# A change to a kernel

A Trainium2 kernel in raw Bass. Each change is traced through the code before it is run; then its result is given, and at the end why.

## The inputs

From the reference program:

~~~python
kernel_name = 'mk_recurrent_d1_jaxref_r4_b70172'
_drawn_inputs = setup_inputs
def setup_inputs(seed: int=0):
    np.random.seed(seed)
    _w = jnp.asarray
    def _L0_attn_setup():
        import jax, jax.numpy as jnp
        import numpy as np
        NUM_HEADS = 16
        key = jax.random.key(seed)
        ks = jax.random.split(key, 11)
        B, S, D = (4, 256, 256)
        M = 128
        hd = D // NUM_HEADS
        s = 0.02
        return {'x': jax.random.normal(ks[0], (B, S, D), jnp.float32), 'Wq': jax.random.normal(ks[1], (D, D), jnp.float32) * s, 'bq': jax.random.normal(ks[2], (D,), jnp.float32) * s, 'Wk': jax.random.normal(ks[3], (D, D), jnp.float32) * s, 'bk': jax.random.normal(ks[4], (D,), jnp.float32) * s, 'Wv': jax.random.normal(ks[5], (D, D), jnp.float32) * s, 'bv': jax.random.normal(ks[6], (D,), jnp.float32) * s, 'Wo': jax.random.normal(ks[7], (D, D), jnp.float32) * s, 'bo': jax.random.normal(ks[8], (D,), jnp.float32) * s, 'rel_k': jax.random.normal(ks[9], (2 * M + 1, hd), jnp.float32), 'rel_v': jax.random.normal(ks[10], (2 * M + 1, hd), jnp.float32)}
    _L0_attn_in = _L0_attn_setup()
    def _L0_ffn_setup():
        import jax, jax.numpy as jnp
        import numpy as np
        D = 256
        H = 1024
        E = 8
        B, N = (2, 512)
        key = jax.random.key(seed)
        ks = jax.random.split(key, 5)
        x = jax.random.normal(ks[0], (B, N, D), dtype=jnp.float32)
        W1 = jax.random.normal(ks[1], (E, D, H), dtype=jnp.float32) / np.sqrt(D)
        W2 = jax.random.normal(ks[2], (E, H, D), dtype=jnp.float32) / np.sqrt(H)
        Wg = jax.random.normal(ks[3], (D, E), dtype=jnp.float32) / np.sqrt(D)
        bg = jax.random.normal(ks[4], (E,), dtype=jnp.float32) * 0.01
        return {'x': x, 'W1': W1, 'W2': W2, 'Wg': Wg, 'bg': bg}
    _L0_ffn_in = _L0_ffn_setup()
    _d = {'L0_attn_x': _L0_attn_in['x'], 'L0_attn_Wq': _L0_attn_in['Wq'], 'L0_attn_bq': _L0_attn_in['bq'], 'L0_attn_Wk': _L0_attn_in['Wk'], 'L0_attn_bk': _L0_attn_in['bk'], 'L0_attn_Wv': _L0_attn_in['Wv'], 'L0_attn_bv': _L0_attn_in['bv'], 'L0_attn_Wo': _L0_attn_in['Wo'], 'L0_attn_bo': _L0_attn_in['bo'], 'L0_attn_rel_k': _L0_attn_in['rel_k'], 'L0_attn_rel_v': _L0_attn_in['rel_v'], 'L0_ffn_W1': _L0_ffn_in['W1'], 'L0_ffn_W2': _L0_ffn_in['W2'], 'L0_ffn_Wg': _L0_ffn_in['Wg'], 'L0_ffn_bg': _L0_ffn_in['bg']}
    _x0 = _d['L0_attn_x']
    _d['L0_attn_x'] = jax.random.normal(jax.random.fold_in(jax.random.key(seed), 1), (2, 2048, 256), dtype=_x0.dtype)
    del _x0
    return _d
def setup_inputs(seed=0):
    import zlib
    import numpy as np
    out = dict(_drawn_inputs(seed))
    spreads = {}
    factors = {'L0_attn_Wq': 4.998,
     'L0_attn_bq': 8.0,
     'L0_attn_Wk': 8.0,
     'L0_attn_bk': 64.0,
     'L0_attn_Wv': 8.0,
     'L0_attn_bv': 25.07,
     'L0_attn_bo': 7.984,
     'L0_attn_rel_k': 4.4,
     'L0_ffn_bg': 7.518}
    for name, (base, spread) in spreads.items():
        noise = np.random.default_rng([zlib.crc32(name.encode()), seed]).standard_normal(out[name].shape)
        drawn = base * np.exp(spread * noise) if base else spread * noise
        out[name] = jnp.asarray(drawn.astype(out[name].dtype))
    for name, factor in factors.items():
        out[name] = (out[name] * factor).astype(out[name].dtype)
    return out
~~~

## The kernel

This version passes the check below. Parts that the changes do not touch are left out, as marked.

~~~python
from contextlib import ExitStack
import concourse.bass as bass
from concourse import mybir
F32 = mybir.dt.float32
BF16 = mybir.dt.bfloat16
I32 = mybir.dt.int32
ALU = mybir.AluOpType
ACT = mybir.ActivationFunctionType
AX_X = mybir.AxisListType.X
P = 128
B, S, D = 2, 2048, 256
HEADS, HD = 16, 16
NBH = HEADS * B
NB = S // P
TILES = B * S // P
DC = D // P
M = 128
NE, FF = 8, 1024
FC = FF // P
XT = TILES + NE
# ... lines 21 to 24 left out
KTERM = (0, 1, 2, 0, 1, 0)
ROWS = len(QTERM) * HD
SHIFTS = 6
# ... lines 28 to 34 stand in the diff
LAG_T = 18
def order(s):
    return s // CH + CH * (s % CH)
def band_blocks(i):
    return [j for j in (i - 1, i, i + 1) if 0 <= j < NB]
# ... lines 40 to 47 left out
def wait(eng, sem, value):
    if not (isinstance(value, int) and value <= 0):
        eng.wait_ge(sem, value)
def chain(eng, sem):
    count = [0]
# ... lines 53 to 57 left out
def project(nc, io, dram, con, x_all, lg_all):
    with ExitStack() as ctx:
        def sb(name, shape, dt):
            return ctx.enter_context(nc.sbuf_tensor(name, shape, dt))
        def sem(name):
            return ctx.enter_context(nc.semaphore(name))
# ... lines 64 to 82 left out
        zeros = sb("zeros", [P, D], F32)
        tp = [ctx.enter_context(nc.psum_tensor(f"tp{i}", [P, 512], F32)) for i in range(2)]
        pq = [ctx.enter_context(nc.psum_tensor(f"pq{i}", [P, 512], F32)) for i in range(2)]
        pv = [ctx.enter_context(nc.psum_tensor(f"pv{i}", [P, 512], F32)) for i in range(2)]
# ... lines 87 to 93 left out
        pads_out = sem("pads_out")
# ... lines 95 to 113 left out
        with nc.Block() as block:
            @block.sync
            def _(sp):
# ... lines 117 to 122 left out
                for k, name in enumerate(("bq", "bk")):
                    sp.dma_start(bqk[:, k, :], io[name]).then_inc(w_in, 16)
                sp.dma_start(bvg[:, 0:D], io["bv"].partition_broadcast(P)).then_inc(w_in, 16)
# ... lines 126 to 135 stand in the diff
                for slot in range(len(KTERM)):
                    sp.dma_start(con["rel_k"][slot * HD:(slot + 1) * HD, :], rk_terms[:, KTERM[slot], :]).then_inc(rk_out, 16)
                with sp.Fori(0, CHUNKS // 2) as pair_i:
                    c0 = pair_i * 2
                    for half in range(2):
                        for u in range(4):
                            sp.wait_ge(split_done, c0 * 4 + half * 4 + u + 1)
                            tab = dram["q_stack"] if u < 2 else dram["k_stack"]
                            which = QTERM if u < 2 else KTERM
                            for slot in range(len(which)):
                                dst = tab[HALF * (u % 2):HALF * (u % 2 + 1), slot * HD:(slot + 1) * HD, bass.ds(c0 * 4 * P + half * 4 * P, 4 * P)]
                                sp.dma_start(dst, terms[u][:, which[slot], :]).then_inc(stacked[u], 16)
                for u in range(4):
                    sp.wait_ge(stacked[u], 16 * 6 * CHUNKS)
                sp.wait_ge(vg_evac, TILES)
# ... lines 151 to 157 stand in the diff
                pool.memset(zeros[:, :], 0.0).then_inc(zero_set, 1)
                pool.memset(con["ident"][:, :], 0.0).then_inc(ident_set, 1)
                pool.memset(con["ident_bf"][:, :], 0.0).then_inc(ident_set, 1)
                pool.wait_ge(ident_set, 2)
                for m in (con["ident"], con["ident_bf"]):
                    pool.affine_select(out=m[:, :], in_=m[:, :], compare_op=ALU.not_equal, fill=1.0, base=0,
                                       pattern=[[-1, P]], channel_multiplier=1).then_inc(ident_set, 1)
            @block.vector
            def _(dve):
                link = chain(dve, norm_link)
                dve.wait_ge(rk_in, 16)
                nc.vector.tensor_copy(rk_ext[:, P:P + 2 * M + 1], rkT[:, :])
                nc.vector.tensor_copy(rk_ext[:, 0:P], rkT[:, 0:1].to_broadcast([HD, P]))
                link(nc.vector.tensor_copy(rk_ext[:, P + 2 * M + 1:WIN], rkT[:, 2 * M:2 * M + 1].to_broadcast([HD, WIN - P - 2 * M - 1])))
# ... lines 172 to 198 left out
                def chunk(c, half, c_first):
                    for k in range(4):
# ... lines 201 to 203 left out
                        nc.vector.tensor_scalar(xr[half][:, k, :], x_all[:, t, :], mean[:, bass.ds(t, 1)], rstd[:, bass.ds(t, 1)],
                                                ALU.subtract, ALU.mult).then_inc(xn_ready, 1)
# ... lines 206 to 225 left out
                with dve.Fori(1, CHUNKS // 2) as pair_i:
                    c0 = pair_i * 2
# ... lines 228 to 230 left out
            def _(act):
# ... lines 232 to 250 left out
                with act.Fori(1, CHUNKS // 2) as pair_i:
                    c0 = pair_i * 2
# ... lines 253 to 255 left out
            def _(pe):
                pe.wait_ge(ident_set, 4)
                pe.wait_ge(w_in, 16 * 8)
                def chunk(c, half, c_first):
                    for k in range(4):
                        pe.wait_ge(xn_ready, c * 4 + k + 1)
                        wait(pe, xT_evac, c * 4 + k - 1)
                        for d in range(DC):
                            mm = nc.tensor.transpose(tp[k % 2][:, d * P:(d + 1) * P], xr[half][:, k, d * P:(d + 1) * P], con["ident"][:, :])
                        mm.then_inc(tr_mm, 1)
                    pe.wait_ge(xT_evac, c * 4 + 4)
                    for u in range(4):
                        w = wq if u < 2 else wk
                        wait(pe, qk_evac, c * 4 + u - 1)
                        for d in range(DC):
                            mm = nc.tensor.matmul(pq[u % 2][:, :], w[:, d, (u % 2) * P:(u % 2 + 1) * P], xT[half][:, d, :],
                                                  start=(d == 0), stop=(d == DC - 1))
                        mm.then_inc(qk_mm, 1)
                    for k in range(4):
                        wait(pe, vg_evac, c * 4 + k - 1)
                        for d in range(DC):
                            mm = nc.tensor.matmul(pv[k % 2][:, 0:D + NE], xT[half][:, d, k * P:(k + 1) * P], wvg[:, d, :],
# ... lines 278 to 281 left out
                with pe.Fori(1, CHUNKS // 2) as pair_i:
                    c0 = pair_i * 2
                    chunk(c0, 0, False)
                    chunk(c0 + 1, 1, False)
def route(nc, dram, con, x_all, lg_all, pos_i, expert_i):
    with ExitStack() as ctx:
        def sb(name, shape, dt):
            return ctx.enter_context(nc.sbuf_tensor(name, shape, dt))
        def sem(name):
            return ctx.enter_context(nc.semaphore(name))
# ... lines 292 to 295 left out
        before = sb("before", [P, P], BF16)
# ... lines 297 to 303 left out
        base = sb("base", [P, TILES, NE], F32)
# ... lines 305 to 319 left out
        with nc.Block() as block:
            @block.gpsimd
            def _(pool):
# ... lines 323 to 326 left out
                pool.affine_select(out=before[:, :], in_=before[:, :], compare_op=ALU.is_gt, fill=0.0, base=0,
                                   pattern=[[1, P]], channel_multiplier=-1).then_inc(tri_set, 1)
# ... lines 329 to 387 left out
def attend(nc, io, dram, con, attn):
    with ExitStack() as ctx:
        def sb(name, shape, dt):
            return ctx.enter_context(nc.sbuf_tensor(name, shape, dt))
        def sem(name):
            return ctx.enter_context(nc.semaphore(name))
        def two(name, shape, dt):
            return [sb(f"{name}{i}", shape, dt) for i in range(2)]
        q_front = two("q_front", [ROWS, S], BF16)
        k_front = two("k_front", [ROWS, S], BF16)
        q_back = two("q_back", [ALLROWS, S], BF16)
        k_left = two("k_left", [ALLROWS, S], BF16)
# ... lines 400 to 408 stand in the diff
        v_near = two("v_near", [P, NB, 32], F32)
        rv_ends = sb("rv_ends", [P, 2, HD], F32)
        rv_win = sb("rv_win", [P, CH, 32], F32)
        part = two("part", [P, NB, 3, CH], F32)
        lm = sb("lm", [P, CH, 3], F32)
        rmax = two("rmax", [P, NB], F32)
        negm = two("negm", [P, NB], F32)
        rel_ends = two("rel_ends", [P, NB, 3], F32)
        sh = sb("sh", [P, CH, 2], F32)
        shb = two("shb", [P, CH, SHIFTS], BF16)
        outT = sb("outT", [P, CW], F32)
        rden = sb("rden", [P, NB], F32)
        zero = sb("zero", [P, CH, 2], F32)
# ... lines 422 to 430 stand in the diff
        qf_in = [sem(f"qf_in{i}") for i in range(2)]
        kf_in = [sem(f"kf_in{i}") for i in range(2)]
# ... lines 433 to 437 left out
        r_mm = sem("r_mm")
        r_evac = sem("r_evac")
# ... lines 440 to 447 left out
        rows_copied = sem("rows_copied")
        band_exp = sem("band_exp")
        prob_out = [sem(f"prob_out{r}") for r in range(4)]
        win_in = [sem(f"win_in{i}") for i in range(2)]
        st_mm = sem("st_mm")
        exp_done = sem("exp_done")
        pv_done = sem("pv_done")
        bandT_mm = sem("bandT_mm")
# ... lines 456 to 461 stand in the diff
        den_ready = sem("den_ready")
        norm_done = sem("norm_done")
        class Step:
            def __init__(self, hb, off):
                self.dn, self.s = divmod(off, NB)
                self.hb = hb
                self.par = self.dn % 2
                self.head = hb + self.dn // 2
                self.n = hb * 2 + self.dn
                self.r, self.g = divmod(self.s, CH)
                self.valid = not isinstance(hb, int) or 0 <= self.n < NBH
            def count(self, per, more):
                return self.sum(2 * per, self.dn * per + more)
            def count2(self, per, more):
                return self.sum(per, self.dn // 2 * per + more)
            def sum(self, per, more):
                return self.hb * per + more if more else (self.hb - 1) * per + per
# ... lines 479 to 493 left out
        with nc.Block() as block:
            @block.sync
            def _(sp):
                sp.dma_start(rv_ends[:, 0, :], io["rel_v"][0, :].partition_broadcast(P)).then_inc(const_in, 16)
                sp.dma_start(rv_ends[:, 1, :], io["rel_v"][2 * M, :].partition_broadcast(P)).then_inc(const_in, 16)
                sp.wait_ge(const_set, 1)
                sp.dma_start(rv_win[:, 0, 0:HD], io["rel_v"][0, :].partition_broadcast(P)).then_inc(const_in, 16)
# ... lines 501 to 507 stand in the diff
                        if x.valid:
                            wait(sp, s1_mm, x.count(64, -64))
                            sp.dma_start(q_front[x.par][:, :], pair_rows(q_tab, x)).then_inc(qf_in[x.par], 16)
                            sp.dma_start(k_front[x.par][:, :], pair_rows(k_tab, x)).then_inc(kf_in[x.par], 16)
                    if off % NB == 2:
                        x = Step(hb, off)
                        if x.valid:
                            wait(sp, st_mm, x.count(64, -64))
# ... lines 516 to 518 left out
                            wait(sp, v_built, x.count(1, 0))
# ... lines 520 to 522 left out
                    x = Step(hb, off + LAG_R - 3)
                    r = x.r
                    if x.valid:
                        sp.wait_ge(r_evac, x.count(16, 4 * r + 4))
                        wait(sp, rel_in[x.par][r], x.count2(32 if r in (0, 3) else 16, 0))
                        sp.dma_start(dram["rel"][x.par, 4 * r:4 * r + 4].rearrange("s p w -> p s w"), rel[r % 2][:, :, :]).then_inc(rel_out[r], 16)
                    y = Step(hb, off - 5)
# ... lines 530 to 536 stand in the diff
                        wait(sp, bandT_mm, x.count(16, 4 * r + 4 - 32))
                        wait(sp, prob_out[r], x.count(16, -16))
                        s0, s1 = 4 * r + (r == 0), 4 * r + 4 - (r == 3)
                        sp.dma_start(band[x.par][:, s0:s1, :], sheared(dram["rel"], x.par, s0, s1 - s0, WIN, WIN - 1, P, BAND)).then_inc(rel_in[x.par][r], 16)
                        if r == 0:
                            sp.dma_start(band[x.par][:, 0, P:BAND], sheared(dram["rel"], x.par, 0, 1, WIN, WIN - 1, 2 * P, BAND - P)[:, 0, :]).then_inc(rel_in[x.par][r], 16)
                        if r == 3:
                            sp.dma_start(band[x.par][:, NB - 1, 0:BAND - P], sheared(dram["rel"], x.par, NB - 1, 1, WIN, WIN - 1, P, BAND - P)[:, 0, :]).then_inc(rel_in[x.par][r], 16)
                    z = Step(hb, off - 13)
# ... lines 546 to 552 stand in the diff
                def sheared(t, par, s, count, width, step_p, first, length):
                    return bass.AP(tensor=t.tensor, offset=t.offset + (par * NB + s) * P * width + first,
                                   ap=[[step_p, P], [P * width, count], [1, length]])
                loop(sp, step)
            @block.gpsimd
            def _(pool):
                pool.memset(rv_win[:, :, :], 0.0).then_inc(const_set, 1)
                pool.memset(zero[:, :, :], 0.0).then_inc(const_set, 1)
                for p in range(2):
                    pool.memset(rel_ends[p][:, :, :], 0.0).then_inc(const_set, 1)
                    pool.memset(part[p][:, :, :, :], LOWEST).then_inc(const_set, 1)
                    pool.memset(band[p][:, 0, 0:P], 0.0).then_inc(const_set, 1)
                    pool.memset(band[p][:, NB - 1, BAND - P:BAND], 0.0).then_inc(const_set, 1)
# ... lines 566 to 572 stand in the diff
                def step(hb, off):
                    x = Step(hb, off + LAG_R - 3)
# ... lines 575 to 580 stand in the diff
                        k = y.count(20, 5 * y.r)
                        four = slice(4 * y.r, 4 * y.r + 4)
                        t = shb[y.r % 2][:, :, :].rearrange("p g (k t) -> p g k t", k=2)
                        pool.wait_ge(negm_ready, g + 1)
                        wait(pool, rows_tp, y.count(4, y.r - 1))
# ... lines 586 to 597 left out
                    z = Step(hb, off)
                    if off % NB == 4 and z.valid:
                        pool.wait_ge(v_in, z.count(16, 16))
                        wait(pool, band_pv, z.count(4, -4))
                        for k in range(2):
                            nc.gpsimd.tensor_tensor(v_far[k][z.par][:, :, 0:HD], v_raw[:, :, :],
                                                    rv_ends[:, k, :].unsqueeze(1).to_broadcast([P, NB, HD]), ALU.add)
                        nc.gpsimd.tensor_copy(v_near[z.par][:, :, 0:HD], v_raw[:, :, :]).then_inc(v_built, 1)
# ... lines 606 to 612 stand in the diff
                    a = Step(hb, off)
                    t = Step(hb, off - LAG_T)
                    x = Step(hb, off + LAG_R)
                    w = Step(hb, off - LAG_T - 1)
                    i = order(a.s)
                    if t.valid and t.s == 0:
                        pe.wait_ge(back_in[t.par], t.count2(48, 48))
                        pe.wait_ge(rows_copied, t.count(4, 4))
                    for u in range(CH):
                        if a.valid:
# ... lines 623 to 625 left out
                            wait(pe, s1_used, a.count(64, 4 * a.s + u - 1))
                            nc.tensor.matmul(ps1[u % 2][:, :], q_front[a.par][:, i * P:(i + 1) * P], k_front[a.par][:, u * CW:(u + 1) * CW],
                                             start=True, stop=True).then_inc(s1_mm, 1)
                        if t.valid:
                            wait(pe, exp_done, t.count(64, 4 * t.s + u - 1))
                            for right, c0, c1 in far_pieces(t.s, u):
                                k = (k_right if right else k_left)[t.par]
                                mm = nc.tensor.matmul(pst[u % 2][:, c0:c1], k[:, t.s * P:(t.s + 1) * P], q_back[t.par][:, u * CW + c0:u * CW + c1],
                                                      start=True, stop=True)
                            mm.then_inc(st_mm, 1)
# ... lines 636 to 650 stand in the diff
                    if w.valid:
                        if w.s == 0:
                            pe.wait_ge(v_built, w.count(1, 1))
                            wait(pe, out_evac, w.count(1, 0))
                        pe.wait_ge(exp_done, w.count(64, 4 * w.s + 4))
                        for nth in range(2):
                            for g in range(CH):
                                pieces = far_pieces(w.s, g)
                                if nth < len(pieces):
                                    right, c0, c1 = pieces[nth]
                                    mm = nc.tensor.matmul(pout[32 * g:32 * g + 32, c0:c1], v_far[right][w.par][:, w.s, :], far_T[w.s % 2][:, g, c0:c1],
# ... lines 662 to 707 stand in the diff
            def _(dve):
                for p in range(2):
                    nc.vector.memset(k_left[p][ROWS:ALLROWS, :], 0.0).then_inc(shift_set, 1)
                    nc.vector.memset(k_right[p][ROWS:ALLROWS, :], 1.0).then_inc(shift_set, 1)
                dve.wait_ge(shift_set, 4)
# ... lines 713 to 722 stand in the diff
                        for u in range(CH):
                            dve.wait_ge(s1_mm, a.count(64, 4 * a.s + u + 1))
# ... lines 725 to 728 left out
                            for kind, sel in pieces:
                                src = ps1[u % 2][:, (sel[0] - CH * u) * P:(sel[-1] + 1 - CH * u) * P]
                                best = part[a.par][:, a.s, kind, u:u + 1]
                                if kind == 2:
                                    b = sel[0] - i + 1
                                    dst = band[a.par][:, a.s, b * P:(b + len(sel)) * P]
                                    ins = nc.vector.tensor_tensor_reduce(dst, src, dst, 1.0, LOWEST, ALU.add, ALU.max, best)
# ... lines 736 to 741 stand in the diff
                            dve.wait_ge(s1_used, a.count(64, 16 * a.r + 16))
                            nc.vector.tensor_reduce(lm[:, :, :], part[a.par][:, four, :, :], AX_X, ALU.max).then_inc(max_link, 1)
# ... lines 744 to 747 left out
                            wait(dve, shift_ready, a.count(4, a.r + 1 - 8))
                            nc.vector.tensor_reduce(rmax[a.par][:, four], lm[:, :, :], AX_X, ALU.max).then_inc(max_link, 1)
                            dve.wait_ge(max_link, k + 3)
                            wait(dve, band_exp, a.count(16, 4 * a.r + 4 - 32))
# ... lines 752 to 758 stand in the diff
                        dve.wait_ge(den_ready, o.count(1, 1))
                        dst = attn[:, o.n, :, :].rearrange("p (g r) d -> p r g d", g=CH)
# ... lines 761 to 772 stand in the diff
                def step(hb, off):
                    e = Step(hb, off - LAG_T - 1 - NB)
                    if e.s == 0 and e.valid:
                        act.wait_ge(band_pv, e.count(4, 4))
                        nc.scalar.activation(outT[:, :], pout[:, :], ACT.Copy).then_inc(out_evac, 1)
# ... lines 778 to 790 stand in the diff
                        wait(act, pv_done, t.count(16, t.s - 1))
                        for u in range(CH):
                            act.wait_ge(st_mm, t.count(64, 4 * t.s + u + 1))
# ... lines 794 to 805 stand in the diff
                            bl = band_blocks(order(s))
# ... lines 807 to 819 stand in the diff
        def sb(name, shape, dt):
            return ctx.enter_context(nc.sbuf_tensor(name, shape, dt))
        def sem(name):
            return ctx.enter_context(nc.semaphore(name))
        def two(name, shape, dt):
            return [sb(f"{name}{i}", shape, dt) for i in range(2)]
        w1 = sb("w1", [P, NE, DC, FF], F32)
        w2 = sb("w2", [P, NE, FC, D], F32)
        xs = two("xs", [P, D], F32)
        xsT = two("xsT", [P, DC, P], F32)
        hid = two("hid", [P, FF], F32)
        hT = two("hT", [P, FC, P], F32)
        ys = two("ys", [P, D], F32)
        px = ctx.enter_context(nc.psum_tensor("px", [P, 512], F32))
        ph = [ctx.enter_context(nc.psum_tensor(f"ph{i}", [P, 512], F32)) for i in range(2)]
        pt = [ctx.enter_context(nc.psum_tensor(f"pt{i}", [P, 512], F32)) for i in range(2)]
        py = ctx.enter_context(nc.psum_tensor("py", [P, 512], F32))
# ... lines 837 to 848 left out
        with nc.Block() as block:
            @block.sync
            def _(sp):
                for h in range(2):
                    sp.dma_start(xs[h][:, :], dram["xs"][h * P:(h + 1) * P, :]).then_inc(xs_in[h], 16)
# ... lines 854 to 857 left out
                def tile(T, h, more):
                    if more:
                        sp.wait_ge(x_tp, T + 1)
                        sp.dma_start(xs[h][:, :], dram["xs"][bass.ds((T + 2) * P, P), :]).then_inc(xs_in[h], 16)
                    sp.wait_ge(y_evac, T + 1)
                    sp.dma_start(dram["ys"][bass.ds(T * P, P), :], ys[h][:, :]).then_inc(y_out[h], 16)
# ... lines 864 to 869 left out
                for h in range(2):
                    sp.wait_ge(y_out[h], 16 * XT // 2)
            @block.tensor
            def _(pe):
                def hidden(T, T0, h, e):
                    pe.wait_ge(xs_in[h], T0 * 8 + 16)
                    wait(pe, x_evac, T)
                    for d in range(DC):
                        mm = nc.tensor.transpose(px[:, d * P:(d + 1) * P], xs[h][:, d * P:(d + 1) * P], con["ident"][:, :])
                    mm.then_inc(x_tp, 1)
                    pe.wait_ge(x_evac, T + 1)
                    for half in range(2):
                        wait(pe, gelu_done, T * 2 + half - 1)
                        for d in range(DC):
                            mm = nc.tensor.matmul(ph[half][:, :], xsT[h][:, d, :], w1[:, e, d, half * 512:(half + 1) * 512],
                                                  start=(d == 0), stop=(d == DC - 1))
                        mm.then_inc(h_mm, 1)
                def output(T, h, e):
                    for half in range(2):
                        pe.wait_ge(gelu_done, T * 2 + half + 1)
                        wait(pe, hT_evac, T * 2 + half - 1)
                        for k in range(4):
                            j = half * 4 + k
                            mm = nc.tensor.transpose(pt[half][:, k * P:(k + 1) * P], hid[h][:, j * P:(j + 1) * P], con["ident"][:, :])
                        mm.then_inc(h_tp, 1)
                    wait(pe, y_evac, T)
                    for j in range(FC):
                        if j % 4 == 0:
                            pe.wait_ge(hT_evac, T * 2 + j // 4 + 1)
                        mm = nc.tensor.matmul(py[:, 0:D], hT[h][:, j, :], w2[:, e, j, :], start=(j == 0), stop=(j == FC - 1))
# ... lines 900 to 943 left out
def finish(nc, io, dram, con, attn, pos_i, out):
    with ExitStack() as ctx:
        def sb(name, shape, dt):
            return ctx.enter_context(nc.sbuf_tensor(name, shape, dt))
        def sem(name):
            return ctx.enter_context(nc.semaphore(name))
        def two(name, shape, dt):
            return [sb(f"{name}{i}", shape, dt) for i in range(2)]
# ... lines 952 to 959 left out
        pa = [ctx.enter_context(nc.psum_tensor(f"pa{i}", [P, 512], F32)) for i in range(2)]
        po = [ctx.enter_context(nc.psum_tensor(f"po{i}", [P, 512], F32)) for i in range(2)]
# ... lines 962 to 974 left out
        with nc.Block() as block:
# ... lines 976 to 1000 left out
            def _(pe):
                pe.wait_ge(wo_in, 32)
                with pe.Fori(0, TILES // 2) as pair_i:
                    t0 = pair_i * 2
                    for h in range(2):
                        t = t0 + h
                        pe.wait_ge(at_ready, t + 1)
                        for d in range(DC):
                            mm = nc.tensor.transpose(pa[h][:, d * P:(d + 1) * P], at[h][:, d * P:(d + 1) * P], con["ident"][:, :])
                        mm.then_inc(a_tp, 1)
                        pe.wait_ge(a_evac, t + 1)
                        for d in range(DC):
                            mm = nc.tensor.matmul(po[h][:, 0:D], aT[h][:, d, :], wo[:, d, :], start=(d == 0), stop=(d == DC - 1))
                        mm.then_inc(o_mm, 1)
            @block.scalar
            def _(act):
                act.wait_ge(y_ld, 16 * TILES)
                def tile(t, h):
                    wait(act, res_ready, t - 1)
                    act.wait_ge(a_tp, t + 1)
                    nc.scalar.activation(aT[h][:, :, :], pa[h][:, 0:D].rearrange("p (c m) -> p c m", c=DC), ACT.Copy).then_inc(a_evac, 1)
# ... lines 1022 to 1029 left out
            def _(dve):
                dve.wait_ge(wo_in, 32)
                def tile(t, t0, h):
                    wait(dve, a_tp, t - 1)
# ... lines 1034 to 1041 left out
                    nc.vector.tensor_tensor(res[h][:, :], res[h][:, :], gate[h][:, :], ALU.mult).then_inc(link_sem, 1)
# ... lines 1043 to 1051 left out
def build(nc, io, out):
    def scratch(name, shape, dt):
        return nc.dram_tensor(name, shape, dt, kind="Internal").ap()
    dram = dict(
        q_stack=scratch("q_stack", [HEADS, ROWS, B * S], BF16),
# ... lines 1057 to 1063 stand in the diff
    with ExitStack() as ctx:
        def sb(name, shape, dt):
            return ctx.enter_context(nc.sbuf_tensor(name, shape, dt))
        con = dict(ident=sb("ident", [P, P], F32), ident_bf=sb("ident_bf", [P, P], BF16), rel_k=sb("rel_k", [ROWS, WIN], BF16))
        pos_i = sb("pos_i", [P, TILES], I32)
        expert_i = sb("expert_i", [P, XT], I32)
        with ExitStack() as early:
            x_all = early.enter_context(nc.sbuf_tensor("x_all", [P, TILES, D], F32))
            lg_all = early.enter_context(nc.sbuf_tensor("lg_all", [P, TILES, NE], F32))
            project(nc, io, dram, con, x_all, lg_all)
            route(nc, dram, con, x_all, lg_all, pos_i, expert_i)
        attn = sb("attn", [P, NBH, NB, HD], F32)
        attend(nc, io, dram, con, attn)
        experts(nc, io, dram, con, expert_i)
# ... lines 1078 to 1102 left out
~~~

## The check

Each version is built for the chip and then run in the instruction-level simulator with its race detector on. The run must end, and the outputs must be finite and agree with the reference within bounds. A version can fail by a data race, a semaphore race, a deadlock, NaN or inf, wrong values, a read of memory that it has not written, or a refusal by the build. The simulator fills memory that was never written with NaN and refuses most reads of bytes that still belong to an earlier tile. The race detector takes semaphore waits and drains, with what follows from them, as order. Queue order serves between TensorE's matmuls and transposes, except in the row-tile case below; on another engine it does not order a compute instruction's write after an earlier compute instruction's read, whatever the distance. It also counts as data races, when nothing orders them, two engines on one PSUM bank and 32-partition quadrant, reads included; two matmuls from different row tiles of one tiling mode into one bank and quadrant; and two Pool instructions in which different Q7 cores both read or both write the same 16 partitions, the cores being counted from each operand's start partition. A wait on an engine's compute instruction covers its earlier compute instructions. Most reads of SBUF or PSUM bytes last written under another tensor's name are refused, padding included.

## Change 1, to the kernel above

~~~diff
--- before.py
+++ after.py
@@ -28,7 +28,7 @@
 ALLROWS = ROWS + SHIFTS
 BAND = 3 * P
 WIN = 4 * P
-PADW = BAND + 2 * P
+NEARW = 2 * M
 CH = 4
 CW = S // CH
 LAG_R = 14
@@ -126,10 +126,6 @@
                 sp.dma_start(bvg[:, D:D + NE], io["bg"].partition_broadcast(P)).then_inc(w_in, 16)
                 sp.dma_start(rkT[:, :], io["rel_kT"]).then_inc(rk_in, 16)
                 sp.wait_ge(zero_set, 1)
-                for p in range(2):
-                    for s in range(NB):
-                        sp.dma_start(dram["band_p"][p, s, :, 0:P], zeros[:, 0:P]).then_inc(pads_out, 16)
-                        sp.dma_start(dram["band_p"][p, s, :, P + BAND:PADW], zeros[:, 0:P]).then_inc(pads_out, 16)
                 for t in range(XT):
                     sp.dma_start(dram["xs"][t * P:(t + 1) * P, :], zeros[:, :]).then_inc(pads_out, 16)
                 sp.wait_ge(rk_split, 3)
@@ -151,7 +147,7 @@
                 for n in range(NBH):
                     sp.dma_start(dram["v"][n], v_all[:, n // 2, NB * (n % 2):NB * (n % 2 + 1), :]).then_inc(v_out, 16)
                 sp.wait_ge(v_out, 16 * NBH)
-                sp.wait_ge(pads_out, 16 * (4 * NB + XT))
+                sp.wait_ge(pads_out, 16 * XT)
                 sp.wait_ge(rk_out, 16 * len(KTERM))
             @block.gpsimd
             def _(pool):
@@ -400,9 +396,11 @@
         k_right = two("k_right", [ALLROWS, S], BF16)
         rel = two("rel", [P, CH, WIN], F32)
         band = two("band", [P, NB, BAND], F32)
-        pwin = two("pwin", [P, CH, WIN], F32)
-        band_T = sb("band_T", [P, CH, BAND], F32)
-        pwin_T = sb("pwin_T", [P, CH, WIN], F32)
+        pwin = two("pwin", [P, CH, NEARW], F32)
+        band_T = two("band_T", [P, CH, BAND], F32)
+        pwin_T = two("pwin_T", [P, CH, NEARW], F32)
+        clip_T = sb("clip_T", [P, CH, 2, P], F32)
+        clip_mask = sb("clip_mask", [P, 2, P], F32)
         far_T = two("far_T", [P, CH, CW], F32)
         v_raw = sb("v_raw", [P, NB, HD], F32)
         v_far = [two(f"v_far{k}", [P, NB, 32], F32) for k in range(2)]
@@ -422,9 +420,11 @@
         ps1 = [ctx.enter_context(nc.psum_tensor(f"ps1_{i}", [P, 512], F32)) for i in range(2)]
         pst = [ctx.enter_context(nc.psum_tensor(f"pst{i}", [P, 512], F32)) for i in range(2)]
         pout = ctx.enter_context(nc.psum_tensor("pout", [P, 512], F32))
-        pta = ctx.enter_context(nc.psum_tensor("pta", [P, 512], F32))
-        ptd = ctx.enter_context(nc.psum_tensor("ptd", [P, 512], F32))
-        prow = ctx.enter_context(nc.psum_tensor("prow", [P, 1024], BF16))
+        prel = ctx.enter_context(nc.psum_tensor("prel", [P, 512], F32))
+        pband = ctx.enter_context(nc.psum_tensor("pband", [P, 512], F32))
+        psmall = ctx.enter_context(nc.psum_tensor("psmall", [P, 512], F32))
+        pnear = psmall[:, 0:NEARW]
+        prow = psmall[0:SHIFTS, NEARW:512].bitcast(BF16)
         const_in = sem("const_in")
         const_set = sem("const_set")
         shift_set = sem("shift_set")
@@ -456,6 +456,7 @@
         bandT_evac = sem("bandT_evac")
         winT_mm = sem("winT_mm")
         winT_evac = sem("winT_evac")
+        clip_ready = sem("clip_ready")
         band_pv = sem("band_pv")
         out_evac = sem("out_evac")
         back_mm = sem("back_mm")
@@ -501,7 +502,7 @@
                 sp.dma_start(rv_win[:, 1, 0:HD], io["rel_v"][0:M, :]).then_inc(const_in, 16)
                 sp.dma_start(rv_win[:, 2, 0:HD], io["rel_v"][M:2 * M, :]).then_inc(const_in, 16)
                 sp.dma_start(rv_win[:, 3, 0:HD], io["rel_v"][2 * M, :].partition_broadcast(P)).then_inc(const_in, 16)
-                sp.wait_ge(const_set, 16)
+                sp.wait_ge(const_set, 19)
                 def step(hb, off):
                     if off % NB == 0:
                         x = Step(hb, off + NB)
@@ -530,7 +531,7 @@
                     if y.valid:
                         sp.wait_ge(band_exp, y.count(16, 4 * y.r + 4))
                         wait(sp, win_in[y.r % 2], y.count(32, 16 * (y.r // 2 + 1) - 32))
-                        sp.dma_start(dram["band_p"][y.par, 4 * y.r:4 * y.r + 4, :, P:P + BAND].rearrange("s p w -> p s w"),
+                        sp.dma_start(dram["band_p"][y.par, 4 * y.r:4 * y.r + 4].rearrange("s p w -> p s w"),
                                      band[y.par][:, 4 * y.r:4 * y.r + 4, :]).then_inc(prob_out[y.r], 16)
                     if x.valid:
                         sp.wait_ge(rel_out[r], x.count(16, 16))
@@ -546,7 +547,7 @@
                     if z.valid:
                         sp.wait_ge(prob_out[z.r], z.count(16, 16))
                         wait(sp, winT_mm, z.count(16, 4 * z.r + 4 - 8))
-                        sp.dma_start(pwin[z.r % 2][:, :, :], sheared(dram["band_p"], z.par, 4 * z.r, 4, PADW, PADW + 1, 0, WIN)).then_inc(win_in[z.r % 2], 16)
+                        sp.dma_start(pwin[z.r % 2][:, :, :], sheared(dram["band_p"], z.par, 4 * z.r, 4, BAND, BAND + 1, 0, NEARW)).then_inc(win_in[z.r % 2], 16)
                 q_tab, k_tab, v_tab = dram["q_stack"], dram["k_stack"], dram["v"]
                 def pair_rows(t, x):
                     return t[x.head, :, x.par * S:(x.par + 1) * S]
@@ -566,7 +567,13 @@
                     for v in (v_far[0][p], v_far[1][p], v_near[p]):
                         pool.memset(v[:, :, HD:HD + 1], 1.0)
                         pool.memset(v[:, :, HD + 1:32], 0.0).then_inc(const_set, 1)
-                pool.wait_ge(const_set, 16)
+                pool.memset(clip_mask[:, :, :], 1.0).then_inc(const_set, 1)
+                pool.wait_ge(const_set, 17)
+                pool.affine_select(out=clip_mask[:, 0, :], in_=clip_mask[:, 0, :], compare_op=ALU.is_gt, fill=0.0, base=0,
+                                   pattern=[[1, P]], channel_multiplier=-1).then_inc(const_set, 1)
+                pool.affine_select(out=clip_mask[:, 1, :], in_=clip_mask[:, 1, :], compare_op=ALU.is_ge, fill=0.0, base=0,
+                                   pattern=[[-1, P]], channel_multiplier=1).then_inc(const_set, 1)
+                pool.wait_ge(const_set, 19)
                 pool.wait_ge(const_in, 16 * 6)
                 def copied(dst, src):
                     return nc.gpsimd.tensor_tensor(dst, src, zero[:, :, :], ALU.add)
@@ -575,6 +582,16 @@
                     if off % CH == 1 and x.valid:
                         pool.wait_ge(r_evac, x.count(16, 4 * x.r + 4))
                         copied(rel_ends[x.par][:, 4 * x.r:4 * x.r + 4, 0:2], rel[x.r % 2][:, :, 0:WIN:WIN - 1]).then_inc(ends_done, 1)
+                    w = Step(hb, off - LAG_T - 1)
+                    if w.valid:
+                        bi = order(w.s)
+                        k0, k1 = int(bi == 0), 2 - int(bi == NB - 1)
+                        pool.wait_ge(bandT_evac, w.count(16, w.s + 1))
+                        if w.g == 0:
+                            wait(pool, band_pv, w.count(4, w.r))
+                        nc.gpsimd.tensor_tensor(clip_T[:, w.g, k0:k1, :],
+                                                band_T[w.r % 2][:, w.g, :].rearrange("p (b c) -> p b c", b=3)[:, 2 * k0:2 * k1 - 1:2, :],
+                                                clip_mask[:, k0:k1, :], ALU.mult).then_inc(clip_ready, 1)
                     y = Step(hb, off - 3)
                     if off % CH == 3 and y.valid:
                         g = y.count(4, y.r)
@@ -606,7 +623,7 @@
                 loop(pool, step)
             @block.tensor
             def _(pe):
-                pe.wait_ge(const_set, 16)
+                pe.wait_ge(const_set, 19)
                 pe.wait_ge(shift_set, 8)
                 pe.wait_ge(const_in, 16 * 6)
                 def step(hb, off):
@@ -636,15 +653,17 @@
                         if u == 1 and x.valid:
                             if x.s == 0:
                                 pe.wait_ge(qf_in[x.par], x.count2(16, 16))
-                            if t.valid or (isinstance(hb, int) and off - LAG_T >= 0):
-                                wait(pe, bandT_evac, t.count(16, t.s))
                             wait(pe, r_evac, x.count(16, x.s))
+                            if t.s == 2:
+                                wait(pe, norm_done, t.count(1, 0))
                             xi = order(x.s)
-                            nc.tensor.matmul(pta[:, :], q_front[x.par][:, xi * P:(xi + 1) * P], con["rel_k"][:, :], start=True, stop=True).then_inc(r_mm, 1)
+                            nc.tensor.matmul(prel[:, :], q_front[x.par][:, xi * P:(xi + 1) * P], con["rel_k"][:, :], start=True, stop=True).then_inc(r_mm, 1)
                     y = Step(hb, off - 5)
                     if off % CH == 1 and y.valid:
                         pe.wait_ge(shift_ready, y.count(4, y.r + 1))
                         wait(pe, rows_copied, y.count(4, y.r))
+                        if w.valid:
+                            wait(pe, winT_evac, w.count(16, w.s + 1))
                         for g in range(CH):
                             mm = nc.tensor.transpose(prow[0:SHIFTS, g * P:(g + 1) * P], shb[y.r % 2][:, g, :], con["ident_bf"][:, :])
                         mm.then_inc(rows_tp, 1)
@@ -662,46 +681,47 @@
                                                           start=(w.s == 0 and nth == 0), stop=False, skip_group_check=True)
                         mm.then_inc(pv_done, 1)
                         if w.g == CH - 1:
-                            pe.wait_ge(bandT_evac, w.count(16, 4 * w.r + 4))
+                            pe.wait_ge(clip_ready, w.count(16, 4 * w.r + 4))
                             pe.wait_ge(winT_evac, w.count(16, 4 * w.r + 4))
                             for b in range(3):
                                 for g in range(CH):
                                     j = CH * g + w.r + b - 1
                                     if 0 <= j < NB:
                                         nc.tensor.matmul(pout[32 * g:32 * g + 32, w.r * P:(w.r + 1) * P], v_near[w.par][:, j, :],
-                                                         band_T[:, g, b * P:(b + 1) * P], start=False, stop=False, skip_group_check=True)
-                            for b in range(CH):
+                                                         band_T[w.r % 2][:, g, b * P:(b + 1) * P], start=False, stop=False, skip_group_check=True)
+                            for k in range(2):
                                 for g in range(CH):
-                                    mm = nc.tensor.matmul(pout[32 * g:32 * g + 32, w.r * P:(w.r + 1) * P], rv_win[:, b, :],
-                                                          pwin_T[:, g, b * P:(b + 1) * P], start=False, stop=(w.r == 3 and b == CH - 1),
+                                    if 0 <= CH * g + w.r + 2 * k - 1 < NB:
+                                        nc.tensor.matmul(pout[32 * g:32 * g + 32, w.r * P:(w.r + 1) * P], rv_win[:, 3 * k, :],
+                                                         clip_T[:, g, k, :], start=False, stop=False, skip_group_check=True)
+                            for b in range(2):
+                                for g in range(CH):
+                                    mm = nc.tensor.matmul(pout[32 * g:32 * g + 32, w.r * P:(w.r + 1) * P], rv_win[:, 1 + b, :],
+                                                          pwin_T[w.r % 2][:, g, b * P:(b + 1) * P], start=False, stop=(w.r == 3 and b == 1),
                                                           skip_group_check=True)
                             mm.then_inc(band_pv, 1)
                     o = Step(hb, off - LAG_T - 2)
                     if o.s == NB - 1 and o.valid:
                         pe.wait_ge(out_evac, o.count(1, 1))
-                        wait(pe, winT_evac, o.count(16, 16 + (1 if not (isinstance(hb, int) and o.n == NBH - 1) else 0)))
+                        wait(pe, r_evac, x.count(16, x.s + 1) if x.valid else NBH * 16)
                         for r in range(CH):
-                            mm = nc.tensor.transpose(ptd[:, r * P:(r + 1) * P], outT[:, r * P:(r + 1) * P], con["ident"][:, :])
+                            mm = nc.tensor.transpose(prel[:, r * P:(r + 1) * P], outT[:, r * P:(r + 1) * P], con["ident"][:, :])
                         mm.then_inc(back_mm, 1)
                     if t.valid:
                         bi = order(t.s)
-                        if x.valid:
-                            pe.wait_ge(r_evac, x.count(16, x.s + 1))
-                        else:
-                            wait(pe, bandT_evac, t.count(16, t.s))
-                            wait(pe, r_evac, NBH * 16)
                         pe.wait_ge(band_exp, t.count(16, t.s + 1))
+                        wait(pe, bandT_evac, t.count(16, t.s))
                         for j in band_blocks(bi):
                             b = j - bi + 1
-                            mm = nc.tensor.transpose(pta[:, b * P:(b + 1) * P], band[t.par][:, t.s, b * P:(b + 1) * P], con["ident"][:, :])
+                            mm = nc.tensor.transpose(pband[:, b * P:(b + 1) * P], band[t.par][:, t.s, b * P:(b + 1) * P], con["ident"][:, :])
                         mm.then_inc(bandT_mm, 1)
                         if t.g == 0:
                             pe.wait_ge(win_in[t.r % 2], t.count(32, 16 * (t.r // 2 + 1)))
                         wait(pe, winT_evac, t.count(16, t.s))
-                        if t.s == 1:
-                            wait(pe, norm_done, t.count(1, 0))
-                        for b in range(CH):
-                            mm = nc.tensor.transpose(ptd[:, b * P:(b + 1) * P], pwin[t.r % 2][:, t.g, b * P:(b + 1) * P], con["ident"][:, :])
+                        if off % CH == 1 and y.valid:
+                            pe.wait_ge(rows_copied, y.count(4, y.r + 1))
+                        for b in range(2):
+                            mm = nc.tensor.transpose(pnear[:, b * P:(b + 1) * P], pwin[t.r % 2][:, t.g, b * P:(b + 1) * P], con["ident"][:, :])
                         mm.then_inc(winT_mm, 1)
                 loop(pe, step)
             @block.vector
@@ -713,10 +733,18 @@
                 for p in range(2):
                     nc.vector.memset(k_left[p][ROWS:ROWS + 3, :], 1.0).then_inc(shift_set, 1)
                     nc.vector.memset(k_right[p][ROWS:ROWS + 3, :], 0.0).then_inc(shift_set, 1)
-                dve.wait_ge(const_set, 16)
+                dve.wait_ge(const_set, 19)
                 def step(hb, off):
                     a = Step(hb, off)
                     i = order(a.s)
+                    w = Step(hb, off - LAG_T - 1)
+                    def near():
+                        dve.wait_ge(winT_mm, w.count(16, w.s + 1))
+                        if w.g == 0:
+                            wait(dve, band_pv, w.count(4, w.r - 1))
+                        nc.vector.tensor_copy(pwin_T[w.r % 2][:, w.g, :], pnear[:, :]).then_inc(winT_evac, 1)
+                    if w.valid and not a.valid:
+                        near()
                     if a.valid:
                         if a.g == 0:
                             dve.wait_ge(rel_in[a.par][a.r], a.count2(32 if a.r in (0, 3) else 16, 32 if a.r in (0, 3) else 16))
@@ -736,6 +764,8 @@
                                 else:
                                     ins = nc.vector.tensor_reduce(best, src, AX_X, ALU.max)
                             ins.then_inc(s1_used, 1)
+                            if u == 1 and w.valid:
+                                near()
                         if a.g == CH - 1:
                             four = slice(4 * a.r, 4 * a.r + 4)
                             k = a.count(12, 3 * a.r)
@@ -752,7 +782,7 @@
                             nc.vector.tensor_scalar(negm[a.par][:, four], rmax[a.par][:, four], -SCALE, None, ALU.mult).then_inc(negm_ready, 1)
                     o = Step(hb, off - LAG_T - 2)
                     if o.s == NB - 1 and o.valid:
-                        back = ptd[:, :].rearrange("p (r g d) -> p r g d", r=CH, g=CH)
+                        back = prel[:, :].rearrange("p (r g d) -> p r g d", r=CH, g=CH)
                         rv = rden[:, :].rearrange("p (r g) -> p r g", r=CH)
                         dve.wait_ge(back_mm, o.count(1, 1))
                         nc.vector.reciprocal(rv, back[:, :, :, HD]).then_inc(den_ready, 1)
@@ -761,12 +791,6 @@
                         for r in range(CH):
                             ins = nc.vector.tensor_tensor(dst[:, r], back[:, r, :, 0:HD], rv[:, r].unsqueeze(2).to_broadcast([P, CH, HD]), ALU.mult)
                         ins.then_inc(norm_done, 1)
-                    t = Step(hb, off - LAG_T)
-                    if t.valid:
-                        dve.wait_ge(winT_mm, t.count(16, t.s + 1))
-                        if t.g == 0:
-                            wait(dve, band_pv, t.count(4, t.r))
-                        nc.vector.tensor_copy(pwin_T[:, t.g, :], ptd[:, :]).then_inc(winT_evac, 1)
                 loop(dve, step)
             @block.scalar
             def _(act):
@@ -778,13 +802,23 @@
                     x = Step(hb, off + LAG_R)
                     t = Step(hb, off - LAG_T)
                     y = Step(hb, off - 5)
+                    w = Step(hb, off - LAG_T - 1)
+                    def turned():
+                        bl = band_blocks(order(w.s))
+                        c0, c1 = (bl[0] - order(w.s) + 1) * P, (bl[-1] - order(w.s) + 2) * P
+                        act.wait_ge(bandT_mm, w.count(16, w.s + 1))
+                        if w.g == 0:
+                            wait(act, band_pv, w.count(4, w.r - 1))
+                        nc.scalar.activation(band_T[w.r % 2][:, w.g, c0:c1], pband[:, c0:c1], ACT.Copy).then_inc(bandT_evac, 1)
                     def relative():
                         act.wait_ge(r_mm, x.count(16, x.s + 1))
                         if x.g == 0:
                             before = Step(hb, off + LAG_R - 8)
                             wait(act, rel_out[before.r], before.count(16, 16) if before.valid else 0)
                             wait(act, ends_done, x.count(4, x.r - 1))
-                        nc.scalar.activation(rel[x.r % 2][:, x.g, :], pta[:, :], ACT.Copy).then_inc(r_evac, 1)
+                        nc.scalar.activation(rel[x.r % 2][:, x.g, :], prel[:, :], ACT.Copy).then_inc(r_evac, 1)
+                    if w.valid and not t.valid:
+                        turned()
                     if x.valid and not t.valid:
                         relative()
                     if t.valid:
@@ -794,12 +828,14 @@
                             for _, c0, c1 in far_pieces(t.s, u):
                                 ins = nc.scalar.activation(far_T[t.s % 2][:, u, c0:c1], pst[u % 2][:, c0:c1], ACT.Exp, scale=SCALE)
                             ins.then_inc(exp_done, 1)
+                            if u == 1 and w.valid:
+                                turned()
                             if u == 1 and x.valid:
                                 relative()
                     if off % CH == 1 and y.valid:
                         act.wait_ge(rows_tp, y.count(4, y.r + 1))
                         rows = q_back[y.par][ROWS:ALLROWS, :].rearrange("k (g r c) -> k g r c", g=CH, r=CH)[:, :, y.r, :]
-                        nc.scalar.activation(rows, prow[0:SHIFTS, 0:CH * P].rearrange("k (g c) -> k g c", g=CH), ACT.Copy).then_inc(rows_copied, 1)
+                        nc.scalar.activation(rows, prow.rearrange("k (g c) -> k g c", g=CH), ACT.Copy).then_inc(rows_copied, 1)
                         act.wait_ge(negm_ready, y.count(4, y.r + 1))
                         for g in range(CH):
                             s = 4 * y.r + g
@@ -807,13 +843,6 @@
                             c0, c1 = (bl[0] - order(s) + 1) * P, (bl[-1] - order(s) + 2) * P
                             nc.scalar.activation(band[y.par][:, s, c0:c1], band[y.par][:, s, c0:c1], ACT.Exp,
                                                  bias=negm[y.par][:, s:s + 1], scale=SCALE).then_inc(band_exp, 1)
-                    if t.valid:
-                        bl = band_blocks(order(t.s))
-                        c0, c1 = (bl[0] - order(t.s) + 1) * P, (bl[-1] - order(t.s) + 2) * P
-                        act.wait_ge(bandT_mm, t.count(16, t.s + 1))
-                        if t.g == 0:
-                            wait(act, band_pv, t.count(4, t.r))
-                        nc.scalar.activation(band_T[:, t.g, c0:c1], pta[:, c0:c1], ACT.Copy).then_inc(bandT_evac, 1)
                 loop(act, step)
 def experts(nc, io, dram, con, expert_i):
     with ExitStack() as ctx:
@@ -1057,7 +1086,7 @@
         k_stack=scratch("k_stack", [HEADS, ROWS, B * S], BF16),
         v=scratch("v_pairs", [NBH, P, NB, HD], F32),
         rel=scratch("rel_scores", [2, NB, P, WIN], F32),
-        band_p=scratch("band_probs", [2, NB, P, PADW], F32),
+        band_p=scratch("band_probs", [2, NB, P, BAND], F32),
         xs=scratch("x_sorted", [XT * P, D], F32),
         ys=scratch("y_sorted", [XT * P, D], F32),
     )
~~~

### Trace

1. The diff, in order.
- PADW goes, NEARW = 256 arrives.
- `band_p` padding DMAs go; the `pads_out` wait drops to 16*XT.
- SBUF: `pwin` shrinks to [P,4,256], `band_T` and `pwin_T` become pairs, `clip_T` and `clip_mask` are new.
- PSUM: `pta`, `ptd`, `prow` become `prel`, `pband` and `psmall`. The last holds `pnear` (columns 0:256) and `prow` (partitions 0:6, columns 256:512 as BF16).
- Semaphore `clip_ready` is new; `const_set` targets go from 16 to 19.
- SP: `band_p` rows are 384 wide; the shear reads 256 columns.
- Pool: builds the masks and multiplies `clip_T`.
- PE: new waits, clip matmuls, back transposes into `prel`, band into `pband`, windows into `pnear`.
- DVE: `near()` runs one step later. ACT: `turned()` likewise.

2. Space. PSUM: ps1 2, pst 2, pout, prel, pband, psmall = 8 banks, exactly all. SBUF bytes per partition: con, pos_i and expert_i 2080; attn 32768; five bf16 pairs 40960; rel 16384; band 49152; pwin 8192; band_T 12288; pwin_T 8192; clip_T 4096; clip_mask 1024; far_T 16384; v_raw 1024; v_far 8192; v_near 4096; rv_ends and rv_win 640; part 1536; lm, rmax, negm, rel_ends 688; sh and shb 128; outT 2048; rden and zero 96. The sum is 209968. The Trainium skill's SBUF page leaves about 208 KiB = 212992 after the descriptor scratch. About 3 KB remain, more than small-tile rounding takes.

3. Window arithmetic. Old: row p read padded column p+m, relative position m-256, over four blocks. New: `sheared(..., BAND, BAND + 1, 0, NEARW)` reads band column p+m', relative position m'-128, from -128 to 127. These are the old blocks 1 and 2, matched by `rv_win[:, 1 + b, :]`. Largest offset is 127*385+255 = 49150, below 49152, and p+m' is at most 382, so no row is crossed. Edge bands hold zeros from the `band[p][:, 0, 0:P]` and NB-1 memsets, and the missing padding is not read.

4. Do the masks cover exactly the rest? Block 0: key c, query p, relative position c-128-p. It is below -128 when p > c. Mask 0 keeps p-c > 0. Block 2: c+128-p is at least 128 when c >= p; mask 1 keeps c-p >= 0. `rv_win[:, 3 * k, :]` selects rel_v[0] or rel_v[2M], the same row on every partition. Column HD of `rv_win` is zero, so the denominator is not counted twice.

5. Clip slices. Middle i: `0:3:2` gives blocks 0 and 2 against masks 0:2. i = 0: k0=1, `2:3:2`, block 2. i = 15: k1=1, `0:1:2`, block 0. Matmuls skip j = -1 and j = 16, so the unwritten parts of `clip_T` and `band_T` are unread. Operands are SBUF only, legal for Pool, and start at partition 0.

6. Constants. 2 + 2*(4+3) = 16, plus the mask memset 17, plus two selects 19. `pool.wait_ge(const_set, 17)` precedes the in-place selects; every consumer waits for 19. No other engine increments it in printed lines.

7. `psmall` is shared by PE, DVE and ACT on quadrant 0. Can two meet? Take T = 21 (absolute off): w.s=2, t.s=3, y.s=16.
- DVE `near()` reads `pnear` after winT_mm 3, from T = 20.
- PE waits `winT_evac` w.s+1 = 3, then writes `prow`.
- ACT reads `prow` after rows_tp, hence after DVE's read.
- PE waits `rows_copied` y.r+1 before the `pnear` transposes; DVE's next read needs those.
So all three are in series. At T = 17 w and t are invalid; T = 18 has t.s = 0 and waits `rows_copied` 4, all rows of head 0. In the tail y is invalid and ACT no longer reads it. The bitcast gives 512 bf16 columns, which `k (g c)` fits; the bf16 transpose output matches `shb` and starts at element 256*4 bytes.

8. `prel`. Relative matmuls wait for r_evac x.s. At T = 16n+35 PE waits r_evac x.s+1, then writes the back transposes. At T+1, t.s = 2 and PE waits norm_done t.count(1,0) = n+1. For n=0: T = 36, t.n = 1, value 1. In the loop form at off = 4, dn = -1, the value is 2hb-1, equal to the norms finished after off 3.

9. That norm_done wait sits under `x.valid`. For head 29, norm falls at T = 499 and x at T = 500 is block 514, invalid, so no wait runs. Does the T = 515 back transpose race DVE's reads of `prel`? PE meanwhile waits winT_evac at T = 500 and later, from `near()` calls issued on DVE after that norm, and a wait on an engine's compute instruction covers its earlier compute instructions. The same covers T = 515 to 531, and the rewrite of `rden`. Closed.

10. `pband`: PE waits bandT_evac t.s before writing; `turned()` reads one step later after bandT_mm w.s+1, over the same c0:c1 blocks the transposes wrote. No other engine touches it.

11. Pair reuse. `band_T[w.r % 2]` is rewritten after band_pv w.r-1, so group r-2 is done. Pool's reads of it precede clip_ready, which PE waited for before band_pv. `pwin_T` follows the same count. `clip_T` is single: Pool at w.g == 0 waits band_pv w.r, group r-1. First trip: values -1 and 0 are skipped. At a head change the previous head's 4 are included.

12. Deadlock, step off. DVE's `near()` needs s1_mm u=0,1 of this step and winT_mm of the last. PE issues its whole u loop before waiting winT_evac; s1 matmuls u=2,3 need s1_used, and u=3's increment follows from u=1, which comes before `near()`. ACT's `turned()` needs bandT_mm of the last step. Pool's clip needs that `turned()`; PE's clip_ready at w.g = 3 needs Pool of this step, whose own waits are on ACT of this step and band_pv of the last. Rows at off%4 == 1 use shift_ready from Pool at off-2. ACT reaches the rows copy without needing later PE work. SP's same-step waits on winT_mm and bandT_mm feed data used at least five steps on. No cycle.

13. Ends. With t invalid and w valid ACT calls `turned()` first; with a invalid DVE calls `near()` first. So w.s = 15 of head 31 is served at T = 530, before the existing o step at 531. The loop driver is left out, but o and e already need T = 531.

14. pout groups: start flags are unchanged and come first; the new clip matmuls use start=False in the same 32-partition outputs and columns. stop moves to b == 1, the new last.

15. Every suspicion closed. The riskiest access is the shared `psmall` bank, closed by the `winT_evac` wait before the row transposes and `pe.wait_ge(rows_copied, y.count(4, y.r + 1))` before the window ones. SBUF is tight but fits. The expected result is a pass; the remaining doubt is the omitted lines and the bitcast view.

Verdict before the run: it passes the check (chance of passing: 87 in 100).

### Result

The version passed the check.

## Why change 1 passed

A near version failed with a data race:

~~~text
PsumBankConflict: PSUM bank conflict (core 0): PE WRITE(psmall) and the earlier DVE READ(psmall) both use PSUM bank 7, partitions 0-31, and nothing orders them: the earlier instruction is DVE instruction #496 and engine PE is only synchronized with DVE instructions through #495.
Prior Instruction I-11076 : DVE TensorCopy wait:S[winT_mm]>=3 out=[dt.float32@pwin_T0_set+512:[[1024, 128], [1, 256]]] in=[dt.float32@psmall_set:[[512, 128], [1, 256]]]  update:S[winT_evac]++1
[cut]
~~~

From that version to this one:

~~~diff
--- before.py
+++ after.py
@@ -663,4 +663,6 @@
                         pe.wait_ge(shift_ready, y.count(4, y.r + 1))
                         wait(pe, rows_copied, y.count(4, y.r))
+                        if w.valid:
+                            wait(pe, winT_evac, w.count(16, w.s + 1))
                         for g in range(CH):
                             mm = nc.tensor.transpose(prow[0:SHIFTS, g * P:(g + 1) * P], shb[y.r % 2][:, g, :], con["ident_bf"][:, :])
@@ -717,4 +719,6 @@
                             pe.wait_ge(win_in[t.r % 2], t.count(32, 16 * (t.r // 2 + 1)))
                         wait(pe, winT_evac, t.count(16, t.s))
+                        if off % CH == 1 and y.valid:
+                            pe.wait_ge(rows_copied, y.count(4, y.r + 1))
                         for b in range(2):
                             mm = nc.tensor.transpose(pnear[:, b * P:(b + 1) * P], pwin[t.r % 2][:, t.g, b * P:(b + 1) * P], con["ident"][:, :])
~~~

The fragile place is bank 7, `psmall`. It holds `pnear` on all partitions and `prow` on partitions 0-5, with PE writing both, DVE reading the first and ACT the second. The code's two added waits put these accesses in series. In step 21, w.s = 2, so `wait(pe, winT_evac, w.count(16, w.s + 1))` requires 3 before the row transposes.

The near version lacks it. Its message names a DVE TensorCopy with `winT_mm`>=3, output `pwin_T0` at +512 (group 2 times 256), and a PE write that nothing orders after it. The window transposes already wait for `winT_evac` t.s = 3 in that step, and the only other PE write to `psmall` is the row transposes into `prow`, which come earlier in that step, so the write is theirs.

The other added wait, `pe.wait_ge(rows_copied, y.count(4, y.r + 1))`, holds the next `pnear` transposes, and so DVE's next read, until ACT has read `prow`. The near version lacked it too; removing it alone was not run.

The deciding rule is one bank and one 32-partition quadrant for one engine at a time, disjoint columns included. The message states the conflict, and the Trainium skill's PSUM page gives the rule, reads included.

The trace in hindsight. The forecast was right. Step 7 decided it: it puts PE, DVE and ACT in series on `psmall` and quotes both waits that the near version lacks. One number there is false: "y.s=16". `Step(hb, 16)` gives dn = 1 and s = 0, so y.s = 0, y.r = 0 and `rows_copied` must reach 5; the order argued is unchanged.

The rest recounts: SBUF 209968 bytes against 212992, largest window offset 49150, `const_set` 19, the norm waits of steps 8 and 9.

Step 13 rested on the left-out loop driver. The pass settles that doubt, the bitcast view of `prow` and the SBUF fit for the check; none of it was run on a chip.

To carry over. When two PSUM tensors with different readers are merged into one bank, list each engine's accesses by bank and quadrant rather than by column. Then check that every write to either part waits for the last read of the other part.
